# Second MoE affine, one expert sum and two final residual adds moved from the Vector engine to GpSimd in the back end's tail

A Trainium2 kernel in raw Bass, reviewed for correctness before it was run.

## The reference

~~~python
import numpy as np
import jax
import jax.numpy as jnp
def _softmax(x, axis=-1):
    return jax.nn.softmax(x, axis=axis)
def _gelu(x):
    return jax.nn.gelu(x, approximate=True)
def _silu(x):
    return jax.nn.silu(x)
def _sigmoid(x):
    return jax.nn.sigmoid(x)
def _layernorm(x, axis=-1, eps=1e-05):
    m = jnp.mean(x, axis=axis, keepdims=True)
    v = jnp.var(x, axis=axis, keepdims=True)
    return (x - m) / jnp.sqrt(v + eps)
def _scatter_add(tgt, idx, src, axis=0):
    return tgt.at[idx].add(src)
def _segment_sum(src, seg, n):
    return jax.ops.segment_sum(src, seg, n)
kernel_name = 'mk_sandwich_d1_jaxref_r8_8c529c'
def setup_inputs(seed: int=0):
    np.random.seed(seed)
    _w = jnp.asarray
    def _L0_attn_setup():
        import jax, jax.numpy as jnp
        import numpy as np
        B, S, H, NH = (1, 512, 128, 16)
        DH = H // NH
        def _split_heads(x):
            b, s, h = x.shape
            return jnp.transpose(x.reshape(b, s, NH, DH), (0, 2, 1, 3))
        key = jax.random.key(seed)
        ks = jax.random.split(key, 9)
        sc = 0.02
        return {'queries': jax.random.normal(ks[0], (B, S, H), jnp.float32), 'keys': jax.random.normal(ks[1], (B, S, H), jnp.float32), 'values': jax.random.normal(ks[2], (B, S, H), jnp.float32), 'Wq_w': jax.random.normal(ks[3], (H, H), jnp.float32) * sc, 'Wq_b': jax.random.normal(ks[4], (H,), jnp.float32) * sc, 'Wk_w': jax.random.normal(ks[5], (H, H), jnp.float32) * sc, 'Wk_b': jax.random.normal(ks[6], (H,), jnp.float32) * sc, 'Wv_w': jax.random.normal(ks[7], (H, H), jnp.float32) * sc, 'Wv_b': jax.random.normal(ks[8], (H,), jnp.float32) * sc}
    _L0_attn_in = _L0_attn_setup()
    def _L0_ffn_setup():
        import jax, jax.numpy as jnp
        import numpy as np
        D = 128
        H = 4
        HD = D // H
        E = 8
        FF = 512
        CAP_FACTOR = 1.0
        def _ln(x, g, b, eps=1e-05):
            mu = jnp.mean(x, -1, keepdims=True)
            v = jnp.mean((x - mu) ** 2, -1, keepdims=True)
            return (x - mu) * jax.lax.rsqrt(v + eps) * g + b
        def _mha(x, w, b, ow, ob):
            L, N, _ = x.shape
            qkv = x @ w.T + b
            q, k, v = jnp.split(qkv, 3, axis=-1)
            rh = lambda t: t.reshape(L, N, H, HD).transpose(1, 2, 0, 3)
            q, k, v = (rh(q), rh(k), rh(v))
            scores = jnp.einsum('nhld,nhmd->nhlm', q, k) / np.float32(np.sqrt(HD))
            attn = jax.nn.softmax(scores, axis=-1)
            o = jnp.einsum('nhlm,nhmd->nhld', attn, v).transpose(2, 0, 1, 3).reshape(L, N, D)
            return o @ ow.T + ob
        def _moe(x, wg, w1, b1, w2, b2):
            L, N, _ = x.shape
            S = L * N
            cap = int(CAP_FACTOR * S) // E
            xf = x.reshape(S, D)
            gates = jax.nn.softmax(xf @ wg, axis=-1)
            idx = jnp.argmax(gates, axis=-1)
            mask1 = jax.nn.one_hot(idx, E, dtype=x.dtype)
            loc = jnp.sum((jnp.cumsum(mask1, 0) - 1.0) * mask1, -1).astype(jnp.int32)
            keep = loc < cap
            gate_val = jnp.take_along_axis(gates, idx[:, None], -1)[:, 0]
            slot = jnp.where(keep, idx.astype(jnp.int32) * cap + loc, E * cap)
            disp = jnp.zeros((E * cap, D), x.dtype).at[slot].set(xf, mode='drop')
            disp = disp.reshape(E, cap, D)
            h = jnp.einsum('ecd,edf->ecf', disp, w1) + b1[:, None, :]
            y = (jnp.einsum('ecf,efd->ecd', h, w2) + b2[:, None, :]).reshape(E * cap, D)
            out = jnp.where(keep[:, None], gate_val[:, None] * y[jnp.minimum(slot, E * cap - 1)], 0.0)
            return out.reshape(L, N, D)
        key = jax.random.key(seed)
        ks = jax.random.split(key, 8)
        L, N = (128, 16)
        s = 0.02
        return {'x': jax.random.normal(ks[0], (L, N, D), jnp.float32), 'in_proj_w': jax.random.normal(ks[1], (3 * D, D), jnp.float32) * s, 'in_proj_b': jnp.zeros((3 * D,), jnp.float32), 'out_proj_w': jax.random.normal(ks[2], (D, D), jnp.float32) * s, 'out_proj_b': jnp.zeros((D,), jnp.float32), 'ln1_g': jnp.ones((D,), jnp.float32), 'ln1_b': jnp.zeros((D,), jnp.float32), 'ln2_g': jnp.ones((D,), jnp.float32), 'ln2_b': jnp.zeros((D,), jnp.float32), 'wg': jax.random.normal(ks[3], (D, E), jnp.float32) * s, 'w1': jax.random.normal(ks[4], (E, D, FF), jnp.float32) * s, 'b1': jnp.zeros((E, FF), jnp.float32), 'w2': jax.random.normal(ks[5], (E, FF, D), jnp.float32) * s, 'b2': jnp.zeros((E, D), jnp.float32)}
    _L0_ffn_in = _L0_ffn_setup()
    _d = {'L0_attn_queries': _L0_attn_in['queries'], 'L0_attn_keys': _L0_attn_in['keys'], 'L0_attn_values': _L0_attn_in['values'], 'L0_attn_Wq_w': _L0_attn_in['Wq_w'], 'L0_attn_Wq_b': _L0_attn_in['Wq_b'], 'L0_attn_Wk_w': _L0_attn_in['Wk_w'], 'L0_attn_Wk_b': _L0_attn_in['Wk_b'], 'L0_attn_Wv_w': _L0_attn_in['Wv_w'], 'L0_attn_Wv_b': _L0_attn_in['Wv_b'], 'L0_ffn_in_proj_w': _L0_ffn_in['in_proj_w'], 'L0_ffn_in_proj_b': _L0_ffn_in['in_proj_b'], 'L0_ffn_out_proj_w': _L0_ffn_in['out_proj_w'], 'L0_ffn_out_proj_b': _L0_ffn_in['out_proj_b'], 'L0_ffn_ln1_g': _L0_ffn_in['ln1_g'], 'L0_ffn_ln1_b': _L0_ffn_in['ln1_b'], 'L0_ffn_ln2_g': _L0_ffn_in['ln2_g'], 'L0_ffn_ln2_b': _L0_ffn_in['ln2_b'], 'L0_ffn_wg': _L0_ffn_in['wg'], 'L0_ffn_w1': _L0_ffn_in['w1'], 'L0_ffn_b1': _L0_ffn_in['b1'], 'L0_ffn_w2': _L0_ffn_in['w2'], 'L0_ffn_b2': _L0_ffn_in['b2']}
    _x0 = _d['L0_attn_queries']
    _d['L0_attn_queries'] = jax.random.normal(jax.random.fold_in(jax.random.key(seed), 1), (8, 512, 128), dtype=_x0.dtype)
    del _x0
    return _d
def reference(L0_attn_queries, L0_attn_keys, L0_attn_values, L0_attn_Wq_w, L0_attn_Wq_b, L0_attn_Wk_w, L0_attn_Wk_b, L0_attn_Wv_w, L0_attn_Wv_b, L0_ffn_in_proj_w, L0_ffn_in_proj_b, L0_ffn_out_proj_w, L0_ffn_out_proj_b, L0_ffn_ln1_g, L0_ffn_ln1_b, L0_ffn_ln2_g, L0_ffn_ln2_b, L0_ffn_wg, L0_ffn_w1, L0_ffn_b1, L0_ffn_w2, L0_ffn_b2):
    def _L0_attn_ref(queries, keys, values, Wq_w, Wq_b, Wk_w, Wk_b, Wv_w, Wv_b):
        import jax, jax.numpy as jnp
        import numpy as np
        B, S, H, NH = (1, 512, 128, 16)
        DH = H // NH
        def _split_heads(x):
            b, s, h = x.shape
            return jnp.transpose(x.reshape(b, s, NH, DH), (0, 2, 1, 3))
        q = jax.nn.relu(queries @ Wq_w.T + Wq_b)
        k = jax.nn.relu(keys @ Wk_w.T + Wk_b)
        v = jax.nn.relu(values @ Wv_w.T + Wv_b)
        qh, kh, vh = (_split_heads(q), _split_heads(k), _split_heads(v))
        score = jnp.einsum('bhsd,bhtd->bhst', qh, kh) / jnp.sqrt(jnp.float32(DH))
        attn = jax.nn.softmax(score, axis=-1)
        a = jnp.einsum('bhst,bhtd->bhsd', attn, vh)
        a = jnp.transpose(a, (0, 1, 3, 2)).reshape(q.shape[0], q.shape[1], q.shape[2])
        return a + queries
    def _L0_ffn_ref(x, in_proj_w, in_proj_b, out_proj_w, out_proj_b, ln1_g, ln1_b, ln2_g, ln2_b, wg, w1, b1, w2, b2):
        import jax, jax.numpy as jnp
        import numpy as np
        D = 128
        H = 4
        HD = D // H
        E = 8
        FF = 512
        CAP_FACTOR = 1.0
        def _ln(x, g, b, eps=1e-05):
            mu = jnp.mean(x, -1, keepdims=True)
            v = jnp.mean((x - mu) ** 2, -1, keepdims=True)
            return (x - mu) * jax.lax.rsqrt(v + eps) * g + b
        def _mha(x, w, b, ow, ob):
            L, N, _ = x.shape
            qkv = x @ w.T + b
            q, k, v = jnp.split(qkv, 3, axis=-1)
            rh = lambda t: t.reshape(L, N, H, HD).transpose(1, 2, 0, 3)
            q, k, v = (rh(q), rh(k), rh(v))
            scores = jnp.einsum('nhld,nhmd->nhlm', q, k) / np.float32(np.sqrt(HD))
            attn = jax.nn.softmax(scores, axis=-1)
            o = jnp.einsum('nhlm,nhmd->nhld', attn, v).transpose(2, 0, 1, 3).reshape(L, N, D)
            return o @ ow.T + ob
        def _moe(x, wg, w1, b1, w2, b2):
            L, N, _ = x.shape
            S = L * N
            cap = int(CAP_FACTOR * S) // E
            xf = x.reshape(S, D)
            gates = jax.nn.softmax(xf @ wg, axis=-1)
            idx = jnp.argmax(gates, axis=-1)
            mask1 = jax.nn.one_hot(idx, E, dtype=x.dtype)
            loc = jnp.sum((jnp.cumsum(mask1, 0) - 1.0) * mask1, -1).astype(jnp.int32)
            keep = loc < cap
            gate_val = jnp.take_along_axis(gates, idx[:, None], -1)[:, 0]
            slot = jnp.where(keep, idx.astype(jnp.int32) * cap + loc, E * cap)
            disp = jnp.zeros((E * cap, D), x.dtype).at[slot].set(xf, mode='drop')
            disp = disp.reshape(E, cap, D)
            h = jnp.einsum('ecd,edf->ecf', disp, w1) + b1[:, None, :]
            y = (jnp.einsum('ecf,efd->ecd', h, w2) + b2[:, None, :]).reshape(E * cap, D)
            out = jnp.where(keep[:, None], gate_val[:, None] * y[jnp.minimum(slot, E * cap - 1)], 0.0)
            return out.reshape(L, N, D)
        y1 = _ln(x + _mha(x, in_proj_w, in_proj_b, out_proj_w, out_proj_b), ln1_g, ln1_b)
        y2 = _ln(y1 + _moe(y1, wg, w1, b1, w2, b2), ln2_g, ln2_b)
        return y2
    x = L0_attn_queries
    x = x + _layernorm(_L0_attn_ref(_layernorm(x, axis=-1), L0_attn_keys, L0_attn_values, L0_attn_Wq_w, L0_attn_Wq_b, L0_attn_Wk_w, L0_attn_Wk_b, L0_attn_Wv_w, L0_attn_Wv_b), axis=-1)
    x = x + _layernorm(_L0_ffn_ref(_layernorm(x, axis=-1), L0_ffn_in_proj_w, L0_ffn_in_proj_b, L0_ffn_out_proj_w, L0_ffn_out_proj_b, L0_ffn_ln1_g, L0_ffn_ln1_b, L0_ffn_ln2_g, L0_ffn_ln2_b, L0_ffn_wg, L0_ffn_w1, L0_ffn_b1, L0_ffn_w2, L0_ffn_b2), axis=-1)
    return x
_drawn_inputs = setup_inputs
def setup_inputs(seed=0):
    import zlib
    import numpy as np
    out = dict(_drawn_inputs(seed))
    spreads = {'L0_ffn_in_proj_b': (0.0, 0.8),
     'L0_ffn_out_proj_b': (0.0, 0.1),
     'L0_ffn_ln1_g': (1.0, 0.2),
     'L0_ffn_ln1_b': (0.0, 0.1),
     'L0_ffn_ln2_g': (1.0, 0.2),
     'L0_ffn_ln2_b': (0.0, 0.1),
     'L0_ffn_b1': (0.0, 0.8),
     'L0_ffn_b2': (0.0, 0.8)}
    factors = {'L0_attn_keys': 8.0,
     'L0_attn_values': 8.0,
     'L0_attn_Wq_w': 8.0,
     'L0_attn_Wq_b': 8.0,
     'L0_attn_Wk_w': 8.0,
     'L0_attn_Wk_b': 8.0,
     'L0_attn_Wv_w': 8.0,
     'L0_attn_Wv_b': 8.0,
     'L0_ffn_in_proj_w': 8.0,
     'L0_ffn_out_proj_w': 5.873,
     'L0_ffn_wg': 7.622,
     'L0_ffn_w1': 8.0,
     'L0_ffn_w2': 8.0}
    for name, (base, spread) in spreads.items():
        noise = np.random.default_rng([zlib.crc32(name.encode()), seed]).standard_normal(out[name].shape)
        drawn = base * np.exp(spread * noise) if base else spread * noise
        out[name] = jnp.asarray(drawn.astype(out[name].dtype))
    for name, factor in factors.items():
        out[name] = (out[name] * factor).astype(out[name].dtype)
    return out
~~~

## The kernel before

This version passed the check below.

Parts that the change does not touch are left out, as marked.

~~~python
import math
import numpy as np
P = 128
D = 128
B = 8
S = 512
G = S // P
NH, DH = 16, 8
NH2, HD2 = 4, 32
E, FF = 8, 512
E2 = E // 2
FC = FF // P
CAP = B * S // E
T = G * B
QB = 4
NQ = NH * B // QB
TC = S // P
PAIR = 2
BL = QB // PAIR
HALF = P // 2
PARTS = 3
PRODUCTS = [(0, 0), (1, 0), (2, 0), (0, 1), (1, 1), (0, 2)]
KROWS = DH * len(PRODUCTS)
SHIFT_ROW = KROWS
KALL = KROWS + PARTS
EPS = 1e-5
IT = NH // PAIR
NT = P // 16
QPG = 2
BIG = 1e30
EARLY = B
MASK_ROW = PARTS
# ... lines 33 to 41 left out
def build(nc, x, keys, values, wq, bq, wk, bk, wv, bv, win, bin_, wout, bout,
# ... lines 43 to 46 left out
    ALU, ACT, AX = mybir.AluOpType, mybir.ActivationFunctionType, mybir.AxisListType
    ADD, SUB, MUL, MAX = ALU.add, ALU.subtract, ALU.mult, ALU.max
    with ExitStack() as ctx:
        def sb(name, shape, dt=F32):
            return ctx.enter_context(nc.sbuf_tensor(name, shape, dt))
        def sem(name):
            return ctx.enter_context(nc.semaphore(name))
        q_dram = nc.dram_tensor("q_parts_dram", (PARTS, P, B * S), BF16, kind="Internal").ap()
        k_dram = nc.dram_tensor("k_rows_dram", (NH, KROWS, S), BF16, kind="Internal").ap()
        a_dram = nc.dram_tensor("attended_dram", (B, NH, DH + 1, S), F32, kind="Internal").ap()
        inv_dram = nc.dram_tensor("inverses_dram", (NH // G, S // D, B, D), F32, kind="Internal").ap()
        ps = ctx.enter_context(nc.psum_tensor("ps", [P, 8, 512], F32))
        X = sb("X", [P, G, B, D])
        XN = sb("XN", [P, G, B, D])
# ... lines 61 to 63 left out
        bv_row = sb("bv_row", [P, D])
        rows = sb("rows", [P, 5, D])
        wg_sb = sb("wg_sb", [P, E])
        w1T = sb("w1T", [P, 2, FC, D])
# ... lines 68 to 70 left out
        W = sb("W", [P, D, E])
# ... lines 72 to 101 left out
        INV = view(space1, 3072, [B, D])
        YT = view(space1, 0, [G, B, P])
        YT_tiles = view(space1, 0, [G, NT, B, 16])
        q_parts = view(space2, 0, [PARTS, B * S], BF16)
        QF, KF, VT = (view(space2, k * 2 * B * P, [2, NT, P]) for k in range(3))
        q_stack = view(space3, 0, [4, BL * S], BF16)
        EX = view(space3, 0, [QPG, 16, P])
# ... lines 109 to 112 left out
        ET = view(space4, 0, [QPG, 16, P])
# ... lines 114 to 116 left out
        OT = view(space5, 0, [G, B, P])
# ... lines 118 to 121 left out
        A = view(space6, 0, [G, B, D])
        k_rows = view(space7, 0, [2, S], BF16)
        SC = view(space7, 256, [2 * G, 16, B])
# ... lines 125 to 132 left out
        row_max = sb("row_max", [P, 2, QB * TC])
        max_rest = sb("max_rest", [P, 2, QB * TC])
        max_parts = sb("max_parts", [P, 2, PAIR, PARTS, BL * TC], BF16)
        max_turned = sb("max_turned", [PARTS * QB * TC, 2, P], BF16)
        attended = sb("attended", [P, 2, S])
        st6 = sb("st6", [P, B, 6])
        small = sb("small", [P, 5, B])
        st6o, smallo, st6l = sb("st6o", [P, B, 6]), sb("smallo", [P, 5, B]), sb("st6l", [P, B, 6])
        PC = sb("PC", [P, 2 * G, 16, B])
        mx, sm2 = sb("mx", [P, 2 * G, 16]), sb("sm2", [P, 2 * G, 16])
        lmax, gate = sb("lmax", [P, T]), sb("gate", [P, T])
        logits = sb("logits", [P, T * E])
        s_x = [sem(f"x_loaded{u}") for u in range(4)]
        s_kv, s_w, s_b, s_bc = (sem(n) for n in ("kv_loaded", "w_loaded", "b_loaded", "bv_row_loaded"))
        s_w12 = [sem("w12_loaded0"), sem("w12_loaded1")]
        s_bin, s_b1, s_b2, s_rows = sem("in_proj_b_loaded"), sem("b1_loaded"), sem("b2_loaded"), sem("rows_loaded")
        s_const = sem("constants_set")
        s_pc, s_dc = sem("pool_chain"), sem("dve_chain")
        s_wt, s_wtc = sem("w_turned"), sem("wT_copied")
        s_kvt, s_kvtc = sem("kv_turned"), sem("kvT_copied")
        s_kp, s_kpe = sem("k_projected"), sem("k_evacuated")
        s_vp, s_vpe = sem("v_projected"), sem("v_evacuated")
        s_ks, s_kst = sem("k_split"), sem("k_stored")
        s_xn, s_xt, s_xtc = sem("x_normed"), sem("x_turned"), sem("xT_copied")
        s_qp, s_qe, s_qs, s_qst = sem("q_projected"), sem("q_evacuated"), sem("q_split"), [sem("q_stored0"), sem("q_stored1")]
        s_var, s_sd = sem("variance_ready"), sem("deviation_ready")
        s_vb = sem("v_biased")
        s_vset = sem("v_heads_set")
        s_ql = [sem(f"stack_loaded{j}") for j in range(4)]
        s_kl = [sem(f"k_rows_loaded{j}") for j in range(2)]
        s_full, s_free = sem("rows_scored"), sem("rows_reduced")
        s_split, s_shift = sem("max_split"), sem("shift_loaded")
        s_sc, s_pr = sem("columns_scored"), sem("probs_ready")
        s_pv, s_pve = sem("pv_ready"), sem("pv_evacuated")
        s_ast = [sem("attended_stored0"), sem("attended_stored1")]
        (s_al, s_dl, s_rc, s_rs, s_rb, s_r1, s_st, s_r2, s_n2, s_n2l, s_r3) = (sem(n) for n in
            ("attended_loaded", "denominators_loaded", "inverses_ready", "inverses_stored", "inverses_loaded",
             "residual1_added", "statistics_ready", "residual2_added", "encoder_input_ready", "last_encoder_input_ready", "out_bias_added"))
        (s_b1t, s_b1c, s_w1t, s_w1c, s_wu, s_Wc) = (sem(n) for n in
            ("b1_turned", "b1T_copied", "w1_turned", "w1T_copied", "w12_multiplied", "W_copied"))
        (s_bw, s_csum, s_csplit, s_cz, s_cl, s_cb) = (sem(n) for n in
            ("b1_w2_multiplied", "c_row_ready", "c_split", "c_rows_cleared", "c_rows_loaded", "c_stack_built"))
        s_rm = sem("row_masks_built")
        (s_t, s_yt, s_pj, s_qkv) = (sem(n) for n in ("tokens_turned", "tokensT_copied", "qkv_projected", "qkv_copied"))
        (s_s2, s_msk, s_sub, s_e2, s_soft) = (sem(n) for n in
            ("scores2_ready", "scores2_reduced", "scores2_less_max", "exp2_done", "softmax2_done"))
        (s_ex, s_ext, s_et, s_av, s_ot) = (sem(n) for n in
            ("probs2_spread", "probs2_turned", "probs2T_copied", "attended2_ready", "attended2_copied"))
        (s_op, s_res, s_n3, s_y1, s_y1l, s_y1t, s_y1c, s_lg, s_lgc, s_oh, s_ge, s_cnt, s_gate) = (sem(n) for n in
            ("out_projected", "residual3_added", "norm3_done", "y1_ready", "y1_last_ready", "y1_turned", "y1T_copied",
             "logits_ready", "logits_copied", "expert_masks_ready", "gate_exp_done", "tokens_counted", "weights_ready"))
        (s_xp, s_sel, s_wa, s_i4, s_n4, s_i5, s_n5, s_y2, s_y2l, s_out) = (sem(n) for n in
            ("experts_done", "expert_selected", "weighed_by_act", "norm4_scale_ready",
             "norm4_done", "norm5_scale_ready", "norm5_done", "output_ready", "last_output_ready", "output_stored"))
        s_mt, s_nm, s_eps, s_oz = sem("masks_turned"), sem("others_ready"), sem("epsilon_set"), sem("others_cleared")
        same = lambda t: t.rearrange("p a b -> p (a b)")
        UNITS = [[(g, b) for g in gs for b in bs] for bs in (range(0, QB), range(QB, B)) for gs in (range(0, 2), range(2, 4))]
        x_tok = x.rearrange("b (g p) f -> g p b f", p=P)
        out_tok = out.rearrange("b (g p) f -> g p b f", p=P)
        def norm_variance(dve, ch, src, st6, small):
            for b in range(B):
                ins = dve.bn_stats(st6[:, b, :], src(b))
            ch.done(ins)
            ch.wait()
            norm_smalls(dve, ch, st6, small)
        def st64(g):
            return (st6, st6o, st6, st6l)[g]
        def small4(g):
            return smallo if g % 2 else small
        def st65(g):
            return st6 if g == G - 1 else st6p
        def small5(g):
            return small if g == G - 1 else smallp
        def norm_smalls(dve, ch, st6, small):
            me, m2e, mo, m2o = (st6[:, :, j] for j in (1, 2, 4, 5))
            mean, diff, var = (small[:, j, :] for j in range(3))
            ch.done(dve.tensor_tensor(mean, me, mo, ADD))
            ch.done(dve.tensor_tensor(diff, me, mo, SUB))
            ch.done(dve.tensor_tensor(var, m2e, m2o, ADD))
            ch.wait()
            ch.done(dve.scalar_tensor_tensor(small[:, 4, :], diff, D / 4.0, diff, MUL, MUL))
            ch.wait()
            dve.tensor_tensor(var, var, small[:, 4, :], ADD).then_inc(s_var, 1)
        def norm_invert(dve, ch, k, small, ready=None):
            dve.wait_ge(s_sd, k + 1)
            ch.done(dve.reciprocal(small[:, 3, :], small[:, 2, :]))
            ch.wait()
            ins = dve.scalar_tensor_tensor(small[:, 4, :], small[:, 0, :], -0.5, small[:, 3, :], MUL, MUL)
            if ready is None:
                ch.done(ins)
                ch.wait()
            else:
                ins.then_inc(ready, 1)
        def norm_apply(dve, src, dst, small, which=range(B)):
            for b in which:
                ins = dve.tensor_scalar(dst(b), src(b), small[:, 3, b:b + 1], small[:, 4, b:b + 1], MUL, ADD)
            return ins
        def norm(dve, ch, k, src, dst):
            norm_variance(dve, ch, src, st6, small)
            norm_invert(dve, ch, k, small)
            return norm_apply(dve, src, dst, small)
        def tiles(t, g):
            return lambda b: t[:, g, b, :]
        LAST1, LAST2, NORM4 = G, G + 2, 2 * G + 2
        LN1 = [G + 1] + [G + 2 + g for g in range(1, G)]
        TAIL = [(4, 0), (4, 1), (5, 0), (5, 1), (4, 2), (5, 2), (4, 3), (5, 3)]
# ... lines 239 to 295 left out
        def copy_folded(act, r):
            act.wait_ge(s_wu, E2 * (r + 1))
            act.copy(W[:, :, E2 * r:E2 * r + E2].rearrange("p d e -> p e d"),
                     ps[:, W_BANK, :].rearrange("p (e d) -> p e d", d=D)).then_inc(s_Wc, 1)
        def bcast(row, k):
            return row.rearrange("p (o f) -> p o f", o=1).broadcast_to([P, k, D])
        def back_end_sp(sp):
            for g in range(G):
                if g < G - 1:
                    sp.wait_ge(s_y2, g + 1)
                else:
                    sp.wait_ge(s_y2l, 1)
                sp.dma_start(out_tok[g], A[:, g]).then_inc(s_out, 16)
            sp.wait_ge(s_out, 16 * G)
        def pool_norm(pool, ch, src, dst):
            me, m2e, mo, m2o = (st6p[:, :, j] for j in (1, 2, 4, 5))
# ... lines 312 to 315 left out
            ch.wait()
            ch.done(pool.tensor_tensor(square, diff, diff, MUL))
            ch.done(pool.tensor_scalar(mean, mean, 0.5, None, MUL))
            ch.wait()
            ch.done(pool.tensor_scalar(square, square, D / 4.0, None, MUL))
            ch.wait()
            ch.done(pool.tensor_tensor(var, var, square, ADD))
            ch.wait()
            ch.done(pool.tensor_scalar(var, var, 1.0 / D, EPS, MUL, ADD))
            ch.wait()
            ch.done(pool.tensor_tensor(inv, var, neg_half[:], ALU.pow))
# ... lines 327 to 329 left out
            ch.wait()
            return pool.tensor_tensor(dst, dst, over_f(inv), MUL)
        def pool_divide(pool, ch, g):
            pool.wait_ge(s_al, 64 * (g + 1))
            pool.wait_ge(s_rb, 64 * (g + 1))
            ch.done(pool.tensor_tensor(A[:, g], A[:, g], INV, MUL))
            ch.wait()
            pool.tensor_tensor(A[:, g], A[:, g], XN[:, g], ADD).then_inc(s_r1, 1)
        def pool_residual(pool, ch, g):
            pool.wait_ge(s_st, 2 * g + 1)
            ch.done(pool_norm(pool, ch, A[:, g], A[:, g]))
            ch.wait()
            pool.tensor_tensor(X[:, g], X[:, g], A[:, g], ADD).then_inc(s_r2, 1)
        def pool_input(pool, ch, g):
            pool.wait_ge(s_st, 2 * g + 2)
            pool_norm(pool, ch, X[:, g], A[:, g]).then_inc(s_n2, 1)
            pool.wait_ge(s_n2, g + 1)
            pool.tensor_tensor(XN[:, g], A[:, g], bcast(rows[:, 4, :], B), ADD).then_inc(s_r3, 1)
        def dve_invert(dve, g):
            dve.wait_ge(s_dl, 64 * (g + 1))
            dve.reciprocal(den_sb[:], den_sb[:]).then_inc(s_rc, 1)
        def dve_statistics(dve, ready, g, src, tc):
            if tc == 0:
                dve.wait_ge(ready, g + 1)
            for b in (2 * tc, 2 * tc + 1):
                ins = dve.bn_stats(st6p[:, b, :], src[:, g, b, :])
            if tc == TC - 1:
                ins.then_inc(s_st, 1)
        def back_end_pool(pool, ch):
            def spread(g, half):
                q = QPG * g + half
                pool.wait_ge(s_soft, q + 1)
                if g:
                    pool.wait_ge(s_ext, 2 * q - 2)
                for h in range(NH2):
                    pool.tensor_tensor(
                        EX[:, half, 4 * h:4 * h + 4, :].rearrange("p t (m n) -> p t m n", n=16),
                        PC[:, q, 4 * h:4 * h + 4, :].rearrange("p t (m o) -> p t m o", o=1).broadcast_to([P, 4, B, 16]),
                        same_row[:].rearrange("p (o m n) -> p o m n", o=1, n=16).broadcast_to([P, 4, B, 16]),
                        MUL).then_inc(s_ex, 1)
            def affine1(g):
                pool.wait_ge(s_n3, g + 1)
                for row, op in ((0, MUL), (1, ADD)):
                    for lo in (0, QB):
                        half = A[:, g, lo:lo + QB]
                        ins = pool.tensor_tensor(half, half, bcast(rows[:, row, :], QB), op)
                        if op == MUL or lo == 0:
                            ch.done(ins)
                        else:
                            ins.then_inc(s_y1, 1)
                    ch.wait()
            spread(0, 0)
            spread(0, 1)
            pool_divide(pool, ch, G - 1)
            spread(1, 0)
            spread(1, 1)
            affine1(0)
            spread(2, 0)
            pool.wait_ge(s_n2l, 1)
            pool.tensor_tensor(XN[:, G - 1], A[:, G - 1], bcast(rows[:, 4, :], B), ADD).then_inc(s_r3, 1)
            spread(2, 1)
            affine1(1)
            spread(3, 0)
            spread(3, 1)
            affine1(2)
        def first_group(pe, piece):
            half = piece % 2
            if piece < 2:
                if piece == 0:
                    pe.wait_ge(s_free, 8 * NQ)
                    pe.wait_ge(s_n2, 1)
                for b in range(QB * half, QB * half + QB):
                    mm = pe.transpose(ps[:, half, (b % QB) * P:(b % QB + 1) * P], A[:, 0, b, :], ident[:])
                if half == 1:
                    mm.then_inc(s_t, 1)
            elif piece < 6:
                j, first = ((3, 2), (4, 0))[piece // 2 - 1]
                if piece == 2:
                    pe.wait_ge(s_yt, 2)
                mm = pe.matmul(ps[:, first + half, :], wT[:, j, :], same(YT[:, 0])[:, half * 512:half * 512 + 512],
                               start=True, stop=True)
                if half == 1:
                    mm.then_inc(s_pj, 1)
            else:
                if piece == 6:
                    pe.wait_ge(s_qkv, 1)
                for t in range(4 * half, 4 * half + 4):
                    mm = pe.matmul(ps[:, 2 + half, (t % 4) * P:(t % 4 + 1) * P], YT[:, 0, t, :], wT[:, 5, :],
                                   start=True, stop=True)
                if half == 1:
                    mm.then_inc(s_pj, 1)
        def expert_bank(k):
            return 2 * (k % 2) if k < EARLY else 2 * ((k - EARLY) % 3)
        def turned_mask(g):
            bank, lo = (5, 5, 6, 7)[g], B * E
            return ps[:, bank, lo:lo + P // 2].bitcast(BF16)
        LOGITS_BANK = [5, 5, 6, 7]
        def back_end_pe(pe):
            def turn(src, banks, done):
                for b in range(B):
                    mm = pe.transpose(ps[:, banks + b // 4, (b % 4) * P:(b % 4 + 1) * P], src[:, b, :], ident[:])
                mm.then_inc(done, 1)
            def turn_tokens(g, bank=4):
                if g < G - 1:
                    pe.wait_ge(s_n2, g + 1)
                else:
                    pe.wait_ge(s_n2l, 1)
                turn(A[:, g], bank, s_t)
            def project(g, bank=4):
                pe.wait_ge(s_yt, 2 * g + 2)
                if g >= 2:
                    pe.wait_ge(s_res, g - 1)
                for j, first in ((3, bank + 2), (4, bank)):
                    for half in range(2):
                        mm = pe.matmul(ps[:, first + half, :], wT[:, j, :], same(YT[:, g])[:, half * 512:half * 512 + 512],
                                       start=True, stop=True)
                    mm.then_inc(s_pj, 1)
                pe.wait_ge(s_qkv, 3 * g + 1)
                for t in range(NT):
                    mm = pe.matmul(ps[:, bank + 2 + t // 4, (t % 4) * P:(t % 4 + 1) * P], YT[:, g, t, :],
                                   wT[:, 5, :], start=True, stop=True)
                mm.then_inc(s_pj, 1)
# ... lines 452 to 466 left out
            def route(g):
                pe.wait_ge(s_y1c, 2 * g + 2)
                for b in range(B):
                    mm = pe.matmul(ps[:, LOGITS_BANK[g], b * E:(b + 1) * E], YT[:, g, b, :], wg_sb[:], start=True, stop=True)
                mm.then_inc(s_lg, 1)
            def turn_mask(g):
                pe.wait_ge(s_oh, g + 1)
                pe.transpose(turned_mask(g), maskp[:, g].rearrange("p k c -> p (k c)"), ident16[:]).then_inc(s_mt, 1)
            def experts(k):
                g, b = k // B, k % B
                bank = expert_bank(k)
                for half in range(2):
                    cols = slice(half * 512, half * 512 + 512)
                    pe.matmul(ps[:, bank + half, :], others[:, g, b // 2, :], c_stack[:, b % 2, cols],
                              start=True, stop=False)
                    mm = pe.matmul(ps[:, bank + half, :], YT[:, g, b, :], W[:].rearrange("p d e -> p (d e)")[:, cols],
                                   start=False, stop=True)
                mm.then_inc(s_xp, 1)
            def spread_turned(q, pair, bank):
                pe.wait_ge(s_ex, NH2 * q + 2 * (pair + 1))
# ... lines 487 to 508 left out
            def tile(k):
                if k < 2:
                    pe.wait_ge(s_msk, 2 * G)
                elif k < EARLY:
                    pe.wait_ge(s_sel, k - 1)
                elif k == EARLY + 2:
                    pe.wait_ge(s_ot, 2 * G)
                    pe.wait_ge(s_lgc, 2)
                else:
                    pe.wait_ge(s_sel, k - 1 if k < EARLY + 2 else k - 2)
                if k % B == 0:
                    pe.wait_ge(s_nm, QB * (k // B + 1))
# ... lines 521 to 607 left out
        def back_end_act(act):
# ... lines 609 to 613 left out
            def project(g, between=None, bank=4):
                for j, dst, first in ((0, QF, bank + 2), (1, KF, bank)):
                    act.wait_ge(s_pj, 3 * g + j + 1)
                    act.activation(same(dst[:, g % 2]), ps[:, first:first + 2, :].rearrange("p a b -> p (a b)"),
                                   ACT.Identity, bias=bias_col[:, 3 + j:4 + j]).then_inc(s_qkv, 1)
                    if j == 0 and between:
                        between()
                act.wait_ge(s_pj, 3 * g + 3)
                act.copy(same(VT[:, g % 2]), ps[:, bank + 2:bank + 4, :].rearrange("p a b -> p (a b)")).then_inc(s_qkv, 1)
            def copy_y1(g, bank):
                act.wait_ge(s_y1t, g + 1)
                for half in range(2):
                    act.copy(same(YT[:, g, 4 * half:4 * half + 4]), ps[:, bank + half, :]).then_inc(s_y1c, 1)
            def copy_logits(g):
                act.wait_ge(s_lg, g + 1)
# ... lines 629 to 690 left out
            for half in range(2):
                act.wait_ge(s_y1t, G + half)
                act.copy(same(YT[:, G - 1, QB * half:QB * half + QB]), ps[:, 7 - half, :]).then_inc(s_y1c, 1)
            copy_logits(G - 1)
            act.wait_ge(s_oh, G)
            act.activation(gexp[:], lsub[:], ACT.Exp).then_inc(s_ge, 1)
            act.wait_ge(s_gate, 1)
            def weigh(g):
                act.wait_ge(s_sel, B * (g + 1))
                for b in range(B):
                    ins = act.activation(YT[:, g, b, :], YT[:, g, b, :], ACT.Copy, scale=gate[:, B * g + b:B * g + b + 1])
                ins.then_inc(s_wa, 1)
            def apply(g, ready, scale, done, which=range(B)):
                act.wait_ge(ready, g + 1)
# ... lines 705 to 707 left out
                ins.then_inc(done, 1)
            apply4 = lambda g, which=range(B): apply(g, s_i4, small4(g), s_n4, which)
            apply5 = lambda g, which=range(B): apply(g, s_i5, small5(g), s_n5, which)
            root4 = lambda g: root(act, tail(4, g), small4(g))
            root5 = lambda g: root(act, tail(5, g), small5(g))
# ... lines 713 to 730 left out
        def back_end_dve(dve, ch):
# ... lines 732 to 740 left out
            def normalise(q):
# ... lines 742 to 746 left out
                dve.tensor_tensor(PC[:, q], PC[:, q], sm2[:, q].rearrange("p (a o) -> p a o", o=1).broadcast_to([P, 16, B]),
                                  MUL).then_inc(s_soft, 1)
            def residual(g):
                if g == G - 1:
                    dve.wait_ge(s_r3, G)
                dve.wait_ge(s_op, g + 1)
                dve.tensor_tensor(same(A[:, g]), ps[:, 6:8, :].rearrange("p a b -> p (a b)"), same(XN[:, g]),
                                  ADD).then_inc(s_res, 1)
            def variance1(g):
# ... lines 756 to 762 left out
            def choose(g):
# ... lines 764 to 770 left out
                ch.wait()
                ch.done(dve.tensor_tensor_scan(cum[:, cols], first_e[:, cols], eq[:, cols], 0.0, MUL, ADD))
                ch.wait()
                by_pair = lambda v: v.rearrange("p (k c) -> p k c", c=2 * E)
                dve.scalar_tensor_tensor(maskp[:, g, :, MASK_ROW:MASK_ROW + 2 * E], by_pair(cum[:, cols]), 1.0,
                                         by_pair(eq[:, cols]), ALU.is_equal, MUL).then_inc(s_oh, 1)
            def copy_others(g):
                dve.wait_ge(s_mt, g + 1)
                if g == 0:
                    dve.wait_ge(s_oz, 1)
                for k in range(QB):
                    rows_k = slice(32 * k, 32 * k + 32)
                    ins = dve.tensor_scalar(others[rows_k, g, k, :], turned_mask(g)[rows_k, :], -1.0, 1.0, MUL, ADD)
                    ins.then_inc(s_nm, 1)
            def select(k):
                bank = expert_bank(k)
                dve.wait_ge(s_xp, k + 1)
                dve.tensor_reduce(YT[:, k // B, k % B, :], ps[:, bank:bank + 2, :].rearrange("p a (d e) -> p (a d) e", e=E),
                                  AX.X, MAX).then_inc(s_sel, 1)
            last = G - 1
            compact(0)
# ... lines 792 to 838 left out
            for lo in (0, QB):
# ... lines 840 to 842 left out
                ch.wait()
                ch.done(dve.tensor_tensor(half, half, bcast(rows[:, 0, :], QB), MUL))
                ch.wait()
                dve.tensor_tensor(half, half, bcast(rows[:, 1, :], QB), ADD).then_inc(s_y1l, 1)
                select(6 if lo == 0 else 7)
            select(8)
# ... lines 849 to 858 left out
            ch.done(dve.reciprocal(gate[:], gate[:]))
            dve.wait_ge(s_cnt, 1)
            tot_src = ps[:, 6, T * E:2 * T * E].rearrange("p (g b e) -> p e b g", g=G, e=E)
            for e in range(E):
                ins = dve.tensor_copy(tot[:, e], tot_src[:, e])
            ch.done(ins)
            ch.wait()
            flat = lambda v: v[:].rearrange("p e b g -> p (e b g)")
            ch.done(dve.tensor_tensor_scan(flat(incl), first_t[:], flat(tot), 0.0, MUL, ADD))
            ch.wait()
            ch.done(dve.tensor_tensor(flat(incl), flat(incl), flat(tot), SUB))
            ch.wait()
            for g in range(G):
                ins = dve.tensor_tensor(place[:].rearrange("p (g b e) -> p g b e", g=G, e=E)[:, g],
                                        ps[:, 6, 0:T * E].rearrange("p (g b e) -> p g b e", g=G, e=E)[:, g],
                                        incl[:, :, :, g].rearrange("p e b -> p b e"), ADD)
            ch.done(ins)
            ch.wait()
            by_pair = place[:].rearrange("p (k c) -> p k c", c=2 * E)
            masks = maskp[:].rearrange("p g k c -> p (g k) c")[:, :, MASK_ROW:MASK_ROW + 2 * E]
            ch.done(dve.scalar_tensor_tensor(by_pair, by_pair, CAP + 0.5, masks, ALU.is_lt, MUL))
            ch.wait()
            ch.done(dve.tensor_reduce(lmax[:], by_e(place[:]), AX.X, ADD))
            ch.wait()
            dve.tensor_tensor(gate[:], gate[:], lmax[:], MUL).then_inc(s_gate, 1)
            dve.wait_ge(s_gate, 1)
            def weigh(k):
                g, b = k // B, k % B
                return dve.scalar_tensor_tensor(A[:, g, b, :], YT[:, g, b, :], gate[:, k:k + 1], A[:, g, b, :], MUL, ADD)
            def last_tile(b):
                k = (G - 1) * B + b
                select(k)
                dve.wait_ge(s_sel, k + 1)
                ch.done(weigh(k))
                ch.wait()
                ch.done(dve.bn_stats(st64(G - 1)[:, b, :], A[:, G - 1, b, :]))
            def variance4(g):
                if g >= 2:
                    dve.wait_ge(s_n4, g - 1)
                norm_variance(dve, ch, tiles(A, g), st64(g), small4(g))
            def scale4(g):
                norm_invert(dve, ch, tail(4, g), small4(g), s_i4)
            def affine2(g):
                dve.wait_ge(s_n4, g + 1)
                ch.done(dve.tensor_tensor(A[:, g], A[:, g], bcast(rows[:, 2, :], B), MUL))
                ch.wait()
                ch.done(dve.tensor_tensor(A[:, g], A[:, g], bcast(rows[:, 3, :], B), ADD))
                ch.wait()
            def variance5(g):
                if 1 <= g < G - 1:
                    dve.wait_ge(s_n5, g)
                norm_variance(dve, ch, tiles(A, g), st65(g), small5(g))
            def scale5(g):
                norm_invert(dve, ch, tail(5, g), small5(g), s_i5)
            def sum_up(g):
                dve.wait_ge(s_wa, g)
                ch.done(dve.tensor_tensor(same(A[:, g]), same(A[:, g]), same(YT[:, g]), ADD))
                ch.wait()
            def last_residual(g):
                dve.wait_ge(s_n5, g + 1)
                dve.tensor_tensor(same(A[:, g]), same(A[:, g]), same(X[:, g]), ADD).then_inc(s_y2, 1)
            select(12)
            for b in range(B):
                ins = weigh(b)
            ch.done(ins)
            ch.wait()
            select(13)
            variance4(0)
            select(14)
            scale4(0)
            select(15)
            select(16)
            select(17)
            affine2(0)
            select(18)
            sum_up(1)
            select(19)
            variance4(1)
            select(20)
            variance5(0)
            select(21)
            scale4(1)
            scale5(0)
            select(22)
            select(23)
            last_residual(0)
            last_tile(0)
            affine2(1)
            last_tile(1)
            variance5(1)
            last_tile(2)
            sum_up(2)
            last_tile(3)
            scale5(1)
            variance4(2)
            last_tile(4)
            scale4(2)
            last_tile(5)
            last_residual(1)
            last_tile(6)
            affine2(2)
            last_tile(7)
            variance5(2)
            scale5(2)
            g, odd = G - 1, range(1, B, 2)
            dve.wait_ge(s_n4, 2)
            norm_smalls(dve, ch, st64(g), small4(g))
            norm_invert(dve, ch, tail(4, g), small4(g), s_i4)
            dve.wait_ge(s_i4, G)
            ch.done(norm_apply(dve, tiles(A, g), tiles(A, g), small4(g), odd))
            last_residual(2)
            ch.wait()
            affine2(g)
            variance5(g)
            scale5(g)
            dve.wait_ge(s_i5, G)
            ch.done(norm_apply(dve, tiles(A, g), tiles(A, g), small5(g), odd))
            ch.wait()
            dve.wait_ge(s_n5, G)
            dve.tensor_tensor(same(A[:, g]), same(A[:, g]), same(X[:, g]), ADD).then_inc(s_y2l, 1)
        def ring(n):
            return ps[:, 2 * (n % 2):2 * (n % 2) + 2, :]
        col_bank = lambda v: 4 + v % 3
        def column_item(kappa, tc, m):
            return 1 + (TC * QB + 1) * kappa + QB * tc + m + (1 if tc > 1 and kappa + 1 < NQ else 0)
        def turn_item(kappa):
            return (TC * QB + 1) * (kappa - 1) + 1 + 2 * QB if kappa else 0
        COLUMN_ITEMS = column_item(NQ - 1, TC - 1, QB - 1) + 1
        PV = 7
        block = ctx.enter_context(nc.Block())
        @block.sync
        def _(sp):
            for u, unit in enumerate(UNITS):
                for g, b in (unit[0], unit[QB]):
                    sp.dma_start(X[:, g, b:b + QB], x_tok[g][:, b:b + QB]).then_inc(s_x[u], 16)
            for j, row in enumerate((bq, bk, bv)):
                sp.dma_start(bias_col[:, j:j + 1], row.rearrange("(p o) -> p o", o=1)).then_inc(s_b, 16)
            sp.dma_start(bv_row[:], bv.rearrange("(o f) -> o f", o=1).broadcast_to([P, D])).then_inc(s_bc, 16)
            def load_weights(r):
                es = slice(E2 * r, E2 * r + E2)
                sp.dma_start(w1_sb[r], w1[es].rearrange("e p f -> p e f")).then_inc(s_w12[r], 16)
                if r == 0:
                    sp.dma_start(view(space4, E2 * FF, [E2, FC, D]),
                                 w2[es].rearrange("e (c p) d -> p e c d", p=P)).then_inc(s_w12[r], 16)
                else:
                    sp.dma_start(view(space3, 2048, [E2, FC, D]),
                                 w2[es].rearrange("e (c p) d -> p e c d", p=P)).then_inc(s_w12[r], 16)
            sp.dma_start(b1_sb[:], b1).then_inc(s_b1, 16)
            load_weights(0)
            for j in range(3):
# ... lines 1009 to 1017 left out
            for j, r in enumerate((ln1g, ln1b, ln2g, ln2b, bout)):
                sp.dma_start(rows[:, j, :], r.rearrange("(o f) -> o f", o=1).broadcast_to([P, D])).then_inc(s_rows, 16)
            sp.dma_start(wg_sb[:], wg).then_inc(s_rows, 16)
            def store_q(half):
# ... lines 1022 to 1065 left out
            def load_inverses(g):
                sp.wait_ge(s_rs, 16 * (g + 1))
                for h in range(NH // G):
                    src = inv_dram[h:h + 1].rearrange("o j b f -> o j (b f)").broadcast_to([DH, S // D, B * D])
                    sp.dma_start(same(INV[32 * h:32 * h + 32]), src).then_inc(s_rb, 16)
            store_q(0)
            sp.wait_ge(s_kst, 16 * len(PRODUCTS))
# ... lines 1073 to 1113 left out
        def _(pool):
# ... lines 1115 to 1166 left out
            def build(kappa):
# ... lines 1168 to 1173 left out
                if kappa == 2:
                    pool.wait_ge(s_const, 6)
                    for h in range(NH2):
                        ch.done(pool.affine_select(out=own_row[:], in_=own_row[:], compare_op=ALU.not_equal, fill=1.0,
                                                   base=-HD2 * h, pattern=[[0, B], [-1, 16]], channel_multiplier=1))
                        ch.wait()
                    pool.tensor_scalar(other_row[:], own_row[:], -1.0, BIG, ADD, MUL).then_inc(s_rm, 1)
                if kappa == 6:
                    pool.wait_ge(s_cl, 16 * E2 * QB)
# ... lines 1183 to 1391 left out
        def _(dve):
# ... lines 1393 to 1442 left out
            def first_group_copies():
# ... lines 1444 to 1448 left out
                for j, dst, first in ((0, QF, 2), (1, KF, 0)):
                    dve.wait_ge(s_pj, j + 1)
                    dve.tensor_scalar(same(dst[:, 0]), ps[:, first:first + 2, :].rearrange("p a b -> p (a b)"),
                                      bias_col[:, 3 + j:4 + j], None, ADD).then_inc(s_qkv, 1)
                dve.wait_ge(s_pj, 3)
                dve.tensor_copy(same(VT[:, 0]), ps[:, 2:4, :].rearrange("p a b -> p (a b)")).then_inc(s_qkv, 1)
            def slot(kappa, between):
                for tc in range(TC):
# ... lines 1457 to 1474 left out
NAMES = ["L0_attn_queries", "L0_attn_keys", "L0_attn_values", "L0_attn_Wq_w", "L0_attn_Wq_b", "L0_attn_Wk_w",
# ... lines 1476 to 1478 left out
def kernel(**inputs):
# ... lines 1480 to 1484 left out
    for name in NAMES:
        a = np.ascontiguousarray(inputs[name])
        arrays[f"in_{name}"] = a
        args.append(nc.dram_tensor(f"in_{name}", a.shape, mybir.dt.from_np(a.dtype), kind="ExternalInput").ap())
    args.append(nc.dram_tensor("out_0", (B, S, D), mybir.dt.float32, kind="ExternalOutput").ap())
# ... lines 1490 to 1493 left out
~~~

## The change

The Vector engine carries most of the tail: selects, norm statistics, affines and residuals for all four groups. The change gives GpSimd, which is idle after `affine1(2)`, the elementwise work of groups 0 and 1: `affine2(0)`, the sum for group 1, `affine2(1)` and both final residual adds. Two new semaphores, `s_sum` and `s_aff`, hand the results back to the Vector engine before its `variance4(1)`, `variance5(0)` and `variance5(1)`. The output stores keep waiting on `s_y2`, as before.

~~~diff
--- before.py
+++ after.py
@@ -180,11 +180,11 @@
             ("probs2_spread", "probs2_turned", "probs2T_copied", "attended2_ready", "attended2_copied"))
         (s_op, s_res, s_n3, s_y1, s_y1l, s_y1t, s_y1c, s_lg, s_lgc, s_oh, s_ge, s_cnt, s_gate) = (sem(n) for n in
             ("out_projected", "residual3_added", "norm3_done", "y1_ready", "y1_last_ready", "y1_turned", "y1T_copied",
              "logits_ready", "logits_copied", "expert_masks_ready", "gate_exp_done", "tokens_counted", "weights_ready"))
-        (s_xp, s_sel, s_wa, s_i4, s_n4, s_i5, s_n5, s_y2, s_y2l, s_out) = (sem(n) for n in
-            ("experts_done", "expert_selected", "weighed_by_act", "norm4_scale_ready",
-             "norm4_done", "norm5_scale_ready", "norm5_done", "output_ready", "last_output_ready", "output_stored"))
+        (s_xp, s_sel, s_wa, s_sum, s_i4, s_n4, s_aff, s_i5, s_n5, s_y2, s_y2l, s_out) = (sem(n) for n in
+            ("experts_done", "expert_selected", "weighed_by_act", "summed_by_pool", "norm4_scale_ready",
+             "norm4_done", "affine2_done", "norm5_scale_ready", "norm5_done", "output_ready", "last_output_ready", "output_stored"))
         s_mt, s_nm, s_eps, s_oz = sem("masks_turned"), sem("others_ready"), sem("epsilon_set"), sem("others_cleared")
         same = lambda t: t.rearrange("p a b -> p (a b)")
         UNITS = [[(g, b) for g in gs for b in bs] for bs in (range(0, QB), range(QB, B)) for gs in (range(0, 2), range(2, 4))]
         x_tok = x.rearrange("b (g p) f -> g p b f", p=P)
@@ -377,8 +377,13 @@
                             ch.done(ins)
                         else:
                             ins.then_inc(s_y1, 1)
                     ch.wait()
+            def affine2(g):
+                pool.wait_ge(s_n4, g + 1)
+                ch.done(pool.tensor_tensor(A[:, g], A[:, g], bcast(rows[:, 2, :], B), MUL))
+                ch.wait()
+                pool.tensor_tensor(A[:, g], A[:, g], bcast(rows[:, 3, :], B), ADD).then_inc(s_aff, 1)
             spread(0, 0)
             spread(0, 1)
             pool_divide(pool, ch, G - 1)
             spread(1, 0)
@@ -391,8 +396,16 @@
             affine1(1)
             spread(3, 0)
             spread(3, 1)
             affine1(2)
+            affine2(0)
+            pool.wait_ge(s_wa, 1)
+            pool.tensor_tensor(same(A[:, 1]), same(A[:, 1]), same(YT[:, 1]), ADD).then_inc(s_sum, 1)
+            pool.wait_ge(s_n5, 1)
+            pool.tensor_tensor(same(A[:, 0]), same(A[:, 0]), same(X[:, 0]), ADD).then_inc(s_y2, 1)
+            affine2(1)
+            pool.wait_ge(s_n5, 2)
+            pool.tensor_tensor(same(A[:, 1]), same(A[:, 1]), same(X[:, 1]), ADD).then_inc(s_y2, 1)
         def first_group(pe, piece):
             half = piece % 2
             if piece < 2:
                 if piece == 0:
@@ -906,8 +919,10 @@
                 ch.wait()
             def variance5(g):
                 if 1 <= g < G - 1:
                     dve.wait_ge(s_n5, g)
+                if g < 2:
+                    dve.wait_ge(s_aff, g + 1)
                 norm_variance(dve, ch, tiles(A, g), st65(g), small5(g))
             def scale5(g):
                 norm_invert(dve, ch, tail(5, g), small5(g), s_i5)
             def sum_up(g):
@@ -928,23 +943,20 @@
             scale4(0)
             select(15)
             select(16)
             select(17)
-            affine2(0)
             select(18)
-            sum_up(1)
             select(19)
+            dve.wait_ge(s_sum, 1)
             variance4(1)
             select(20)
             variance5(0)
             select(21)
             scale4(1)
             scale5(0)
             select(22)
             select(23)
-            last_residual(0)
             last_tile(0)
-            affine2(1)
             last_tile(1)
             variance5(1)
             last_tile(2)
             sum_up(2)
@@ -953,9 +965,8 @@
             variance4(2)
             last_tile(4)
             scale4(2)
             last_tile(5)
-            last_residual(1)
             last_tile(6)
             affine2(2)
             last_tile(7)
             variance5(2)
~~~

## The check

The check is the build for the chip, then a run in the instruction-level simulator with its race detector on. The run must end, and the outputs must be finite and agree with the reference within bounds. The ways it can end:

A. it passes
B. a data race: two accesses to the same memory (SBUF, PSUM or DRAM) that nothing orders, a PSUM bank conflict among them
C. a semaphore race: a wait that different increments can meet, or an increment or clear that is not ordered with a wait and can change what the wait sees
D. deadlock or hang: instructions wait on each other for ever, whether the build finds the cycle, the simulator stops, or the run times out
E. NaN or inf turns up in an output or on the way
F. wrong values: finite, but they differ from the reference by more than the check allows
G. a read of memory that was never written or still holds another tile's data, or an access out of bounds
H. the build refuses the kernel: no space, an operand or instruction that the hardware rules do not allow, or a check of the builder such as low-precision accumulation
I. the chip stops the program with an error

## The review, before the run

**Output handshake, `s_y2`.** This place deserves the least trust. Before the change, `last_residual(0)`, `(1)` and `(2)` all ran on the Vector engine, so the count stood for groups 0, 1, 2 in program order. Now GpSimd makes the increments for groups 0 and 1, and the Vector engine still makes the one for group 2 through `last_residual(2)`. SP still does `sp.wait_ge(s_y2, g + 1)` and then stores `A[:, g]`.

- Wait for 1: the Vector engine reaches `last_residual(2)` only after `variance5(1)`, which waits `s_aff >= 2`. GpSimd issues `affine2(1)` after its group 0 residual. The first increment is therefore always group 0's.
- Wait for 2: the GpSimd add for group 1 waits `s_n5 >= 2`. The Vector add for group 2 waits `s_n5 >= 3`. Both are released by ScalarE, and neither waits for the other.
- The group 1 add is GpSimd's last instruction and raises only `s_y2`. Only SP waits on `s_y2`, and SP raises only `s_out`, which only SP waits on in the code shown. Nothing can carry its completion to the Vector engine.
- The value 2 can thus be group 0 plus group 1, or group 0 plus group 2. In the second case SP stores `A[:, 1]` while GpSimd may still be adding `X[:, 1]` into it.
- In likely timing group 1 finishes first, since the Vector engine still has `variance4(2)`, four `last_tile` calls, `affine2(2)` and `variance5(2)` to do. Values would probably be right, but the order is not enforced. Elsewhere the kernel splits such counters by engine (`s_n2`/`s_n2l`, `s_y1`/`s_y1l`).

**`s_sum`.** There is one increment and one wait, before `variance4(1)`. GpSimd waits `s_wa >= 1`, so `YT[:, 1]` has been weighed. `s_wa` follows `s_sel >= 16`, which follows group 1's experts and so `affine1(1)`. The earlier GpSimd write of `A[:, 1]` is covered, including its second half, which raises `s_y1` and not the chain.

**`s_aff`.** There are two increments, both from GpSimd; the waits are 1 and 2 in `variance5`. ScalarE's `apply5` follows `s_i5` from the Vector engine, so it is ordered after the affine transitively.

**GpSimd's own dependences.**
- The two steps of `affine2` have `ch.done` and `ch.wait` between them.
- The group 0 residual follows `s_n5 >= 1`, which follows `variance5(0)` and `s_aff >= 1`.
- `affine2(1)` follows `s_n4 >= 2`, which follows `s_sum`.
- The group 1 residual follows `s_n5 >= 2`, which follows `s_aff >= 2`.

**Vector waits that disappeared.**
- `s_n4 >= 1` from the old `affine2(0)` now arrives through `s_aff`, and `variance4(2)` also waits for it.
- The `s_n5` waits of the moved residuals are repeated in `variance5(1)` and `variance5(2)`, so `smallp` is not overwritten early.
- The last group's `smallo` still has `dve.wait_ge(s_n4, 2)`.

**Deadlock.** GpSimd needs `s_n4 >= 1` (after `scale4(0)`, before `select(15)`), then `s_wa >= 1` (after `select(15)`). The Vector engine blocks on `s_sum` only after `select(19)`. GpSimd next needs `s_n5 >= 1`, from `scale5(0)`, before `select(22)`. The Vector engine blocks on `s_aff >= 2` only in `variance5(1)`. There is no cycle. The variance order still matches `TAIL`, so the `s_var` and `s_sd` counts hold.

**Legality and numerics.** The moved operands are fp32 SBUF tiles of the same shapes, with no PSUM, which GpSimd cannot reach (the Trainium skill, "GPSIMD Engine Reference"). The arithmetic is unchanged. `rows` is already read by GpSimd in `affine1`. `X[:, 0]` and `X[:, 1]` are final long before. Two more semaphores should fit.

Chances: A 9%, B 9%, C 76%, D 2%, E 0.5%, F 1.5%, G 0.5%, H 1%, I 0.5%.

Forecast: C.

## The result

The version failed with a semaphore race.

~~~text
SemaphoreRace: DVE (I-7979) increments semaphore 215:output_ready from 2 to 3 and is not ordered after SP (I-685)'s wait for it >= 2, which can be met by Pool (I-1314) (incremented it to 2) and also by this update: on hardware the wait may pass after either.
~~~

## The repair

A later version passed the same check. Against the failing version:

~~~diff
--- before.py
+++ after.py
@@ -175,21 +175,21 @@
         s_rm = sem("row_masks_built")
         (s_t, s_yt, s_pj, s_qkv) = (sem(n) for n in ("tokens_turned", "tokensT_copied", "qkv_projected", "qkv_copied"))
         (s_s2, s_msk, s_sub, s_e2, s_soft) = (sem(n) for n in
             ("scores2_ready", "scores2_reduced", "scores2_less_max", "exp2_done", "softmax2_done"))
         (s_ex, s_ext, s_et, s_av, s_ot) = (sem(n) for n in
             ("probs2_spread", "probs2_turned", "probs2T_copied", "attended2_ready", "attended2_copied"))
         (s_op, s_res, s_n3, s_y1, s_y1l, s_y1t, s_y1c, s_lg, s_lgc, s_oh, s_ge, s_cnt, s_gate) = (sem(n) for n in
             ("out_projected", "residual3_added", "norm3_done", "y1_ready", "y1_last_ready", "y1_turned", "y1T_copied",
              "logits_ready", "logits_copied", "expert_masks_ready", "gate_exp_done", "tokens_counted", "weights_ready"))
-        (s_xp, s_sel, s_wa, s_sum, s_i4, s_n4, s_aff, s_i5, s_n5, s_y2, s_y2l, s_out) = (sem(n) for n in
+        (s_xp, s_sel, s_wa, s_sum, s_i4, s_n4, s_aff, s_i5, s_n5, s_y2, s_y2p, s_y2l, s_out) = (sem(n) for n in
             ("experts_done", "expert_selected", "weighed_by_act", "summed_by_pool", "norm4_scale_ready",
-             "norm4_done", "affine2_done", "norm5_scale_ready", "norm5_done", "output_ready", "last_output_ready", "output_stored"))
+             "norm4_done", "affine2_done", "norm5_scale_ready", "norm5_done", "output_ready", "output_ready_by_pool", "last_output_ready", "output_stored"))
         s_mt, s_nm, s_eps, s_oz = sem("masks_turned"), sem("others_ready"), sem("epsilon_set"), sem("others_cleared")
         same = lambda t: t.rearrange("p a b -> p (a b)")
         UNITS = [[(g, b) for g in gs for b in bs] for bs in (range(0, QB), range(QB, B)) for gs in (range(0, 2), range(2, 4))]
         x_tok = x.rearrange("b (g p) f -> g p b f", p=P)
         out_tok = out.rearrange("b (g p) f -> g p b f", p=P)
         def norm_variance(dve, ch, src, st6, small):
             for b in range(B):
                 ins = dve.bn_stats(st6[:, b, :], src(b))
             ch.done(ins)
@@ -296,19 +296,19 @@
         def copy_folded(act, r):
             act.wait_ge(s_wu, E2 * (r + 1))
             act.copy(W[:, :, E2 * r:E2 * r + E2].rearrange("p d e -> p e d"),
                      ps[:, W_BANK, :].rearrange("p (e d) -> p e d", d=D)).then_inc(s_Wc, 1)
         def bcast(row, k):
             return row.rearrange("p (o f) -> p o f", o=1).broadcast_to([P, k, D])
         def back_end_sp(sp):
             for g in range(G):
                 if g < G - 1:
-                    sp.wait_ge(s_y2, g + 1)
+                    sp.wait_ge(s_y2p if g < 2 else s_y2, g + 1 if g < 2 else 1)
                 else:
                     sp.wait_ge(s_y2l, 1)
                 sp.dma_start(out_tok[g], A[:, g]).then_inc(s_out, 16)
             sp.wait_ge(s_out, 16 * G)
         def pool_norm(pool, ch, src, dst):
             me, m2e, mo, m2o = (st6p[:, :, j] for j in (1, 2, 4, 5))
             mean, diff, var, inv, square = (smallp[:, j, :] for j in range(5))
             ch.done(pool.tensor_tensor(mean, me, mo, ADD))
             ch.done(pool.tensor_tensor(diff, me, mo, SUB))
@@ -395,22 +395,22 @@
             spread(2, 1)
             affine1(1)
             spread(3, 0)
             spread(3, 1)
             affine1(2)
             affine2(0)
             pool.wait_ge(s_wa, 1)
             pool.tensor_tensor(same(A[:, 1]), same(A[:, 1]), same(YT[:, 1]), ADD).then_inc(s_sum, 1)
             pool.wait_ge(s_n5, 1)
-            pool.tensor_tensor(same(A[:, 0]), same(A[:, 0]), same(X[:, 0]), ADD).then_inc(s_y2, 1)
+            pool.tensor_tensor(same(A[:, 0]), same(A[:, 0]), same(X[:, 0]), ADD).then_inc(s_y2p, 1)
             affine2(1)
             pool.wait_ge(s_n5, 2)
-            pool.tensor_tensor(same(A[:, 1]), same(A[:, 1]), same(X[:, 1]), ADD).then_inc(s_y2, 1)
+            pool.tensor_tensor(same(A[:, 1]), same(A[:, 1]), same(X[:, 1]), ADD).then_inc(s_y2p, 1)
         def first_group(pe, piece):
             half = piece % 2
             if piece < 2:
                 if piece == 0:
                     pe.wait_ge(s_free, 8 * NQ)
                     pe.wait_ge(s_n2, 1)
                 for b in range(QB * half, QB * half + QB):
                     mm = pe.transpose(ps[:, half, (b % QB) * P:(b % QB + 1) * P], A[:, 0, b, :], ident[:])
                 if half == 1:
~~~

## Which parts matter

Each of these was run through the same check:

- only the part of the repair at lines 184 to 186 (from `(s_xp, s_sel, s_wa, s_sum, s_i4, s_n4, s_aff, s_i5, s_n5, s_y2, s_y2l,`) of the failing version: failed with a semaphore race, as before
- the repair without its part at lines 305 to 305 (from `sp.wait_ge(s_y2, g + 1)`) of the failing version: deadlocked ("DeadlockException: Deadlock detected! / simulate(): machine quiescent with 5 timeline(s) still parked — deadlock: /   core 0 I-685: parked on SemWait { wait: SyncWait { sync_type: semaphore, id: 215, ant_name: Some("output_ready"), wait_mode: sem_ge_imm, wait_value: Some(2), wait_reg: None }, receive_overhead_ns: 0 }")
- the repair without its part at lines 404 to 407 (from `pool.tensor_tensor(same(A[:, 0]), same(A[:, 0]), same(X[:, 0]), ADD).t`) of the failing version: deadlocked ("DeadlockException: Deadlock detected! / simulate(): machine quiescent with 5 timeline(s) still parked — deadlock: /   core 0 I-683: parked on SemWait { wait: SyncWait { sync_type: semaphore, id: 216, ant_name: Some("output_ready_by_pool"), wait_mode: sem_ge_imm, wait_value: Some(1), wait_reg: None }, receive_overhead_ns: 0 }")

## Why

**The cause.** Two engines raise one counter that SP reads as a sequence. Before the change every increment of `s_y2` came from the Vector engine, through `last_residual(0)`, `last_residual(1)` and `last_residual(2)` in program order. Counts 1, 2 and 3 therefore meant groups 0, 1 and 2. The change moves the first two increments to GpSimd, in the adds of `X[:, 0]` and `X[:, 1]`. The third stays on the Vector engine in `last_residual(2)`. SP still waits with `sp.wait_ge(s_y2, g + 1)`.

**How the message comes about.**
- SP's wait for 2 belongs to `g = 1` and guards the store of `A[:, 1]`.
- The increment to 2 by Pool is GpSimd's second on this semaphore, so it is the group 1 residual add.
- The Vector engine has one `s_y2` increment left, the group 2 residual, which the tool saw take the count from 2 to 3.

The Vector add cannot come before GpSimd's first increment. It follows `variance5(1)`, which waits `s_aff` for 2, and GpSimd finishes `affine2(1)` only after its group 0 add.

Nothing in the code shown orders the Vector add against GpSimd's second increment. That add waits for `s_n5` to reach 2, the Vector add waits for 3, and neither waits for the other. GpSimd's last add raises only `s_y2`, on which only SP waits. So the count 2 can be groups 0 and 1 or groups 0 and 2, and in the second case SP may store `A[:, 1]` before its residual has been added. In the run shown GpSimd arrived first, so the tool objects to an order that is possible, not to one that occurred.

**What the repair does.** It adds `s_y2p`, raised only by GpSimd for groups 0 and 1. `s_y2` is left to the Vector engine alone, for group 2. SP now waits `s_y2p` for 1, `s_y2p` for 2 and `s_y2` for 1. Each counter has one writer whose increments come in program order, so each wait can be met by one increment only. This cures the fault: the store of `A[:, 1]` can no longer be released by the group 2 add.

**What the part runs show.**
- The declaration alone failed with a semaphore race, as before. It only supplies the name.
- Without the new waits in `back_end_sp`, `s_y2` receives a single increment, and SP parks on `output_ready` with wait value 2.
- Without the new increments in `back_end_pool`, nothing raises `s_y2p`, and SP parks on `output_ready_by_pool` with wait value 1.

The waits and the increments are thus two halves of one change, and each needs the declaration. The waits and increments of `s_sum` and `s_aff`, the moved arithmetic and the Vector engine's sequence are untouched, and the repaired version passes with them.

**What is not settled.** The failing run does not show whether an output would ever have been wrong, nor whether a data race on `A[:, 1]` would also have been reported.

## On a chip

It could do harm: if the Vector engine's group 2 add completed before GpSimd's group 1 add, SP could start storing `A[:, 1]` without its full residual, and the output for group 1 could be wrong. This rests on the code and on the Trainium skill's page "Trainium Architecture — The Big Picture", by which engines run independently and are ordered only through semaphores. How likely that timing is on a chip is not shown; in the simulated run GpSimd came first.

## The review in hindsight

The review was right. The deciding step was to ask, for each value SP waits for, which increments could produce it, now that `s_y2` had two writers. It closed the wait for 1 through `s_aff >= 2`. It then compared the conditions of the other two adds, `s_n5 >= 2` and `s_n5 >= 3`, and found that "Nothing can carry its completion to the Vector engine."

Its sentence "The value 2 can thus be group 0 plus group 1, or group 0 plus group 2" is what the tool reported: a wait for 2 met by Pool, with a DVE increment not ordered after it. It also judged that GpSimd would probably finish first, and the message bears this out, since DVE took the count from 2 to 3. That did not turn it towards a pass. Its remark that the kernel elsewhere splits such counters by engine, as `s_y1`/`s_y1l` do, is also the form the repair took.

## What to carry to other kernels

When work moves from one engine to another, list every semaphore the moved instructions raise and see whether the old engine still raises any of them. A wait for n on a counter with two writers stands for n particular increments only if no other increment can come before all of those n have. Likely timing does not supply that order. Giving each engine its own counter restored the meaning in this kernel, but increments and waits must change together: either half alone deadlocked here.
